# First hand-synchronised version of the whole tower: embedding gather, three interaction layers with a product ring, and the dense MLP

A Trainium2 kernel in raw Bass, reviewed for correctness before it was run.

## The reference

~~~python
import numpy as np
import jax
import jax.numpy as jnp
def _softmax(x, axis=-1):
    return jax.nn.softmax(x, axis=axis)
def _gelu(x):
    return jax.nn.gelu(x, approximate=True)
def _silu(x):
    return jax.nn.silu(x)
def _sigmoid(x):
    return jax.nn.sigmoid(x)
def _layernorm(x, axis=-1, eps=1e-05):
    m = jnp.mean(x, axis=axis, keepdims=True)
    v = jnp.var(x, axis=axis, keepdims=True)
    return (x - m) / jnp.sqrt(v + eps)
def _scatter_add(tgt, idx, src, axis=0):
    return tgt.at[idx].add(src)
def _segment_sum(src, seg, n):
    return jax.ops.segment_sum(src, seg, n)
kernel_name = 'mk_dlrm_tower_d1_rec_r8_9929d6'
def setup_inputs(seed: int=0):
    np.random.seed(seed)
    _w = jnp.asarray
    def _rec_inputs():
        import jax
        import jax.numpy as jnp
        _tk = jax.random.key(seed)
        dense_ctx = jax.random.normal(jax.random.fold_in(_tk, 190), (1024, 16), jnp.float32)
        ids = jnp.stack([jax.random.randint(jax.random.fold_in(_tk, 200 + f), (1024,), 0, v, jnp.int32) for f, v in enumerate([12500, 1250, 125000, 12500, 12500, 12500, 1000, 125000, 125000, 12500, 1000, 1000, 1000, 1000, 1000, 1250, 125000, 1250, 1000, 125000, 125000, 125000, 1000, 1250, 1250, 12500, 1250, 1250, 1000, 1000, 1000, 1250])], axis=1)
        tbl_0 = 0.05 * jax.random.normal(jax.random.fold_in(_tk, 500 + 0), (12500, 32), jnp.float32)
        tbl_1 = 0.05 * jax.random.normal(jax.random.fold_in(_tk, 500 + 1), (1250, 32), jnp.float32)
        tbl_2 = 0.05 * jax.random.normal(jax.random.fold_in(_tk, 500 + 2), (125000, 32), jnp.float32)
        tbl_3 = 0.05 * jax.random.normal(jax.random.fold_in(_tk, 500 + 3), (12500, 32), jnp.float32)
        tbl_4 = 0.05 * jax.random.normal(jax.random.fold_in(_tk, 500 + 4), (12500, 32), jnp.float32)
        tbl_5 = 0.05 * jax.random.normal(jax.random.fold_in(_tk, 500 + 5), (12500, 32), jnp.float32)
        tbl_6 = 0.05 * jax.random.normal(jax.random.fold_in(_tk, 500 + 6), (1000, 32), jnp.float32)
        tbl_7 = 0.05 * jax.random.normal(jax.random.fold_in(_tk, 500 + 7), (125000, 32), jnp.float32)
        tbl_8 = 0.05 * jax.random.normal(jax.random.fold_in(_tk, 500 + 8), (125000, 32), jnp.float32)
        tbl_9 = 0.05 * jax.random.normal(jax.random.fold_in(_tk, 500 + 9), (12500, 32), jnp.float32)
        tbl_10 = 0.05 * jax.random.normal(jax.random.fold_in(_tk, 500 + 10), (1000, 32), jnp.float32)
        tbl_11 = 0.05 * jax.random.normal(jax.random.fold_in(_tk, 500 + 11), (1000, 32), jnp.float32)
        tbl_12 = 0.05 * jax.random.normal(jax.random.fold_in(_tk, 500 + 12), (1000, 32), jnp.float32)
        tbl_13 = 0.05 * jax.random.normal(jax.random.fold_in(_tk, 500 + 13), (1000, 32), jnp.float32)
        tbl_14 = 0.05 * jax.random.normal(jax.random.fold_in(_tk, 500 + 14), (1000, 32), jnp.float32)
        tbl_15 = 0.05 * jax.random.normal(jax.random.fold_in(_tk, 500 + 15), (1250, 32), jnp.float32)
        tbl_16 = 0.05 * jax.random.normal(jax.random.fold_in(_tk, 500 + 16), (125000, 32), jnp.float32)
        tbl_17 = 0.05 * jax.random.normal(jax.random.fold_in(_tk, 500 + 17), (1250, 32), jnp.float32)
        tbl_18 = 0.05 * jax.random.normal(jax.random.fold_in(_tk, 500 + 18), (1000, 32), jnp.float32)
        tbl_19 = 0.05 * jax.random.normal(jax.random.fold_in(_tk, 500 + 19), (125000, 32), jnp.float32)
        tbl_20 = 0.05 * jax.random.normal(jax.random.fold_in(_tk, 500 + 20), (125000, 32), jnp.float32)
        tbl_21 = 0.05 * jax.random.normal(jax.random.fold_in(_tk, 500 + 21), (125000, 32), jnp.float32)
        tbl_22 = 0.05 * jax.random.normal(jax.random.fold_in(_tk, 500 + 22), (1000, 32), jnp.float32)
        tbl_23 = 0.05 * jax.random.normal(jax.random.fold_in(_tk, 500 + 23), (1250, 32), jnp.float32)
        tbl_24 = 0.05 * jax.random.normal(jax.random.fold_in(_tk, 500 + 24), (1250, 32), jnp.float32)
        tbl_25 = 0.05 * jax.random.normal(jax.random.fold_in(_tk, 500 + 25), (12500, 32), jnp.float32)
        tbl_26 = 0.05 * jax.random.normal(jax.random.fold_in(_tk, 500 + 26), (1250, 32), jnp.float32)
        tbl_27 = 0.05 * jax.random.normal(jax.random.fold_in(_tk, 500 + 27), (1250, 32), jnp.float32)
        tbl_28 = 0.05 * jax.random.normal(jax.random.fold_in(_tk, 500 + 28), (1000, 32), jnp.float32)
        tbl_29 = 0.05 * jax.random.normal(jax.random.fold_in(_tk, 500 + 29), (1000, 32), jnp.float32)
        tbl_30 = 0.05 * jax.random.normal(jax.random.fold_in(_tk, 500 + 30), (1000, 32), jnp.float32)
        tbl_31 = 0.05 * jax.random.normal(jax.random.fold_in(_tk, 500 + 31), (1250, 32), jnp.float32)
        _rk = jax.random.fold_in(_tk, 7)
        W_top1 = 0.0830455 * jax.random.normal(jax.random.fold_in(_tk, 801), (145, 512), jnp.float32)
        W_top2 = 0.0441942 * jax.random.normal(jax.random.fold_in(_tk, 802), (512, 256), jnp.float32)
        W_top3 = 0.0625 * jax.random.normal(jax.random.fold_in(_tk, 803), (256, 1), jnp.float32)
        b_top1 = jnp.zeros((512,), jnp.float32)
        b_top2 = jnp.zeros((256,), jnp.float32)
        return (dense_ctx, ids, tbl_0, tbl_1, tbl_2, tbl_3, tbl_4, tbl_5, tbl_6, tbl_7, tbl_8, tbl_9, tbl_10, tbl_11, tbl_12, tbl_13, tbl_14, tbl_15, tbl_16, tbl_17, tbl_18, tbl_19, tbl_20, tbl_21, tbl_22, tbl_23, tbl_24, tbl_25, tbl_26, tbl_27, tbl_28, tbl_29, tbl_30, tbl_31, W_top1, b_top1, W_top2, b_top2, W_top3)
    dense_ctx, ids, tbl_0, tbl_1, tbl_2, tbl_3, tbl_4, tbl_5, tbl_6, tbl_7, tbl_8, tbl_9, tbl_10, tbl_11, tbl_12, tbl_13, tbl_14, tbl_15, tbl_16, tbl_17, tbl_18, tbl_19, tbl_20, tbl_21, tbl_22, tbl_23, tbl_24, tbl_25, tbl_26, tbl_27, tbl_28, tbl_29, tbl_30, tbl_31, W_top1, b_top1, W_top2, b_top2, W_top3 = _rec_inputs()
    def _L0_rec_setup():
        import jax, jax.numpy as jnp
        import numpy as np
        def _cin(x, Ws, bs):
            B, F, D = x.shape
            h = x
            directs = []
            n_layers = len(Ws)
            for i, (W, b) in enumerate(zip(Ws, bs)):
                O = W.shape[0]
                H = h.shape[1]
                z = jnp.einsum('bhd,bmd,ohm->bod', h, x, W.reshape(O, H, F))
                z = jax.nn.relu(z + b[None, :, None])
                if i < n_layers - 1:
                    half = O // 2
                    h, direct = (z[:, :half, :], z[:, half:, :])
                else:
                    direct = z
                directs.append(direct)
            out = jnp.concatenate(directs, axis=1)
            return jnp.sum(out, axis=-1)
        key = jax.random.key(seed)
        ks = jax.random.split(key, 4)
        B, F, D = (256, 32, 32)
        x = jax.random.normal(ks[0], (B, F, D), dtype=jnp.float32)
        W0 = jax.random.normal(ks[1], (128, 32 * F), dtype=jnp.float32) * 0.05
        W1 = jax.random.normal(ks[2], (128, 64 * F), dtype=jnp.float32) * 0.05
        W2 = jax.random.normal(ks[3], (1, 64 * F), dtype=jnp.float32) * 0.05
        return {'x': x, 'W0': W0, 'b0': jnp.zeros((128,), jnp.float32), 'W1': W1, 'b1': jnp.zeros((128,), jnp.float32), 'W2': W2, 'b2': jnp.zeros((1,), jnp.float32)}
    _L0_rec_all = _L0_rec_setup()
    _L0_rec_in = {k: v for k, v in _L0_rec_all.items() if k in ('W0', 'b0', 'W1', 'b1', 'W2', 'b2')}
    del _L0_rec_all
    return {'dense_ctx': dense_ctx, 'ids': ids, 'tbl_0': tbl_0, 'tbl_1': tbl_1, 'tbl_2': tbl_2, 'tbl_3': tbl_3, 'tbl_4': tbl_4, 'tbl_5': tbl_5, 'tbl_6': tbl_6, 'tbl_7': tbl_7, 'tbl_8': tbl_8, 'tbl_9': tbl_9, 'tbl_10': tbl_10, 'tbl_11': tbl_11, 'tbl_12': tbl_12, 'tbl_13': tbl_13, 'tbl_14': tbl_14, 'tbl_15': tbl_15, 'tbl_16': tbl_16, 'tbl_17': tbl_17, 'tbl_18': tbl_18, 'tbl_19': tbl_19, 'tbl_20': tbl_20, 'tbl_21': tbl_21, 'tbl_22': tbl_22, 'tbl_23': tbl_23, 'tbl_24': tbl_24, 'tbl_25': tbl_25, 'tbl_26': tbl_26, 'tbl_27': tbl_27, 'tbl_28': tbl_28, 'tbl_29': tbl_29, 'tbl_30': tbl_30, 'tbl_31': tbl_31, 'W_top1': W_top1, 'b_top1': b_top1, 'W_top2': W_top2, 'b_top2': b_top2, 'W_top3': W_top3, 'L0_rec_W0': _L0_rec_in['W0'], 'L0_rec_b0': _L0_rec_in['b0'], 'L0_rec_W1': _L0_rec_in['W1'], 'L0_rec_b1': _L0_rec_in['b1'], 'L0_rec_W2': _L0_rec_in['W2'], 'L0_rec_b2': _L0_rec_in['b2']}
def reference(dense_ctx, ids, tbl_0, tbl_1, tbl_2, tbl_3, tbl_4, tbl_5, tbl_6, tbl_7, tbl_8, tbl_9, tbl_10, tbl_11, tbl_12, tbl_13, tbl_14, tbl_15, tbl_16, tbl_17, tbl_18, tbl_19, tbl_20, tbl_21, tbl_22, tbl_23, tbl_24, tbl_25, tbl_26, tbl_27, tbl_28, tbl_29, tbl_30, tbl_31, W_top1, b_top1, W_top2, b_top2, W_top3, L0_rec_W0, L0_rec_b0, L0_rec_W1, L0_rec_b1, L0_rec_W2, L0_rec_b2):
    import jax
    import jax.numpy as jnp
    def _L0_rec_ref(x, W0, b0, W1, b1, W2, b2):
        import jax, jax.numpy as jnp
        import numpy as np
        def _cin(x, Ws, bs):
            B, F, D = x.shape
            h = x
            directs = []
            n_layers = len(Ws)
            for i, (W, b) in enumerate(zip(Ws, bs)):
                O = W.shape[0]
                H = h.shape[1]
                z = jnp.einsum('bhd,bmd,ohm->bod', h, x, W.reshape(O, H, F))
                z = jax.nn.relu(z + b[None, :, None])
                if i < n_layers - 1:
                    half = O // 2
                    h, direct = (z[:, :half, :], z[:, half:, :])
                else:
                    direct = z
                directs.append(direct)
            out = jnp.concatenate(directs, axis=1)
            return jnp.sum(out, axis=-1)
        return _cin(x, (W0, W1, W2), (b0, b1, b2))
    e = jnp.stack([tbl_0[ids[:, 0]], tbl_1[ids[:, 1]], tbl_2[ids[:, 2]], tbl_3[ids[:, 3]], tbl_4[ids[:, 4]], tbl_5[ids[:, 5]], tbl_6[ids[:, 6]], tbl_7[ids[:, 7]], tbl_8[ids[:, 8]], tbl_9[ids[:, 9]], tbl_10[ids[:, 10]], tbl_11[ids[:, 11]], tbl_12[ids[:, 12]], tbl_13[ids[:, 13]], tbl_14[ids[:, 14]], tbl_15[ids[:, 15]], tbl_16[ids[:, 16]], tbl_17[ids[:, 17]], tbl_18[ids[:, 18]], tbl_19[ids[:, 19]], tbl_20[ids[:, 20]], tbl_21[ids[:, 21]], tbl_22[ids[:, 22]], tbl_23[ids[:, 23]], tbl_24[ids[:, 24]], tbl_25[ids[:, 25]], tbl_26[ids[:, 26]], tbl_27[ids[:, 27]], tbl_28[ids[:, 28]], tbl_29[ids[:, 29]], tbl_30[ids[:, 30]], tbl_31[ids[:, 31]]], axis=1)
    z = _L0_rec_ref(e, L0_rec_W0, L0_rec_b0, L0_rec_W1, L0_rec_b1, L0_rec_W2, L0_rec_b2)
    z = z.reshape(z.shape[0], -1)
    h = jnp.concatenate([z, dense_ctx], axis=1)
    h = jnp.maximum(h @ W_top1 + b_top1, 0.0)
    h = jnp.maximum(h @ W_top2 + b_top2, 0.0)
    y = h @ W_top3
    return y
_drawn_inputs = setup_inputs
def setup_inputs(seed=0):
    import zlib
    import numpy as np
    out = dict(_drawn_inputs(seed))
    spreads = {'b_top1': (0.0, 2.0),
     'b_top2': (0.0, 0.447),
     'L0_rec_b0': (0.0, 0.1),
     'L0_rec_b1': (0.0, 0.1)}
    factors = {'tbl_0': 8.0,
     'tbl_1': 8.0,
     'tbl_2': 8.0,
     'tbl_3': 8.0,
     'tbl_4': 8.0,
     'tbl_5': 8.0,
     'tbl_6': 8.0,
     'tbl_7': 8.0,
     'tbl_8': 8.0,
     'tbl_9': 8.0,
     'tbl_10': 8.0,
     'tbl_11': 8.0,
     'tbl_12': 8.0,
     'tbl_13': 8.0,
     'tbl_14': 8.0,
     'tbl_15': 8.0,
     'tbl_16': 8.0,
     'tbl_17': 8.0,
     'tbl_18': 8.0,
     'tbl_19': 8.0,
     'tbl_20': 8.0,
     'tbl_21': 8.0,
     'tbl_22': 8.0,
     'tbl_23': 8.0,
     'tbl_24': 8.0,
     'tbl_25': 8.0,
     'tbl_26': 8.0,
     'tbl_27': 8.0,
     'tbl_28': 8.0,
     'tbl_29': 8.0,
     'tbl_30': 8.0,
     'tbl_31': 8.0,
     'L0_rec_W0': 8.0,
     'L0_rec_W1': 3.63,
     'L0_rec_W2': 8.0,
     'dense_ctx': 3.712}
    for name, (base, spread) in spreads.items():
        noise = np.random.default_rng([zlib.crc32(name.encode()), seed]).standard_normal(out[name].shape)
        drawn = base * np.exp(spread * noise) if base else spread * noise
        out[name] = jnp.asarray(drawn.astype(out[name].dtype))
    for name, factor in factors.items():
        out[name] = (out[name] * factor).astype(out[name].dtype)
    return out
~~~

## The kernel

A first version; none has passed the check yet.

The kernel gathers the embeddings in 32 chunks of 32 batch rows and lays each out in DRAM with its field rows doubled, so that cyclic field shifts become plain loads. VectorE forms the pair products in an eight-slot ring and TensorE contracts them. Layer 0 uses the symmetry of x·x to need only shifts 0 to 16, and layer 2 is factored into a projection of x followed by a dot product with the hidden rows. The five engines run separate streams, with four chunks unrolled per loop trip and semaphore targets computed from the chunk number. A three-layer MLP on the pooled features finishes the job and reuses two of the large buffers.

~~~python
from contextlib import ExitStack
import concourse.bass as bass
from concourse import mybir
F32 = mybir.dt.float32
I32 = mybir.dt.int32
ALU = mybir.AluOpType
ACT = mybir.ActivationFunctionType
AX_X = mybir.AxisListType.X
P = 128
BANK = 512
BATCH, FIELDS, DIM = 1024, 32, 32
HID = 64
CHUNK = 1024
ROWS = CHUNK // DIM
CHUNKS = BATCH * DIM // CHUNK
QUADS = P // FIELDS
PART = CHUNK // QUADS
GATHERS = PART // DIM
ROLLS = 4
H_ROLL = 16
UNROLL = 4
RING = 8
T0, T1 = ROLLS, ROLLS * ROLLS
DENSE = 16
TOP1, TOP2 = 512, 256
M1, M2 = TOP1 // P, TOP2 // P
def x_shift(quad, b):
    return ROLLS * quad + b
def first0(c):
    return (c - 1) * (T0 + T1) + T0 if not isinstance(c, int) or c > 0 else 0
def first1(c):
    last = isinstance(c, int) and c == CHUNKS - 1
    return c * (T0 + T1) + T0 + (0 if last else T0)
def build_tower(nc, gather_ids, row_base, table, w0, w0_swapped, w1, w2, b0, b1, b2,
                dense_t, wt1a, wt1b, bt1, wt2, bt2, wt3, out):
    with ExitStack() as ctx:
        def sb(name, shape, dt=F32):
            return ctx.enter_context(nc.sbuf_tensor(name, shape, dt))
        def psum(name, cols):
            return ctx.enter_context(nc.psum_tensor(name, [P, cols], F32))
        def sem(name):
            return ctx.enter_context(nc.semaphore(name))
        x_dram = nc.dram_tensor("x_dram", [CHUNKS, 2, FIELDS, CHUNK], F32).ap()
        w0_sb = sb("w0_sb", [P, T0 + QUADS, P])
        w0_swap = sb("w0_swap", [P, T0 + QUADS, P])
        w1_sb = sb("w1_sb", [P, T1, P])
        w2_sb = sb("w2_sb", [P, QUADS, HID])
        b0_sb = sb("b0_sb", [P, 1])
        b1_sb = sb("b1_sb", [P, 1])
        b2_sb = sb("b2_sb", [P, 1])
        half_ones = sb("half_ones", [P, FIELDS])
        wt1a_sb = sb("wt1a_sb", [P, TOP1])
        wt1b_sb = sb("wt1b_sb", [1 + DENSE, TOP1])
        wt2_sb = sb("wt2_sb", [P, M1, TOP2])
        wt3_sb = sb("wt3_sb", [P, M2])
        bt1_sb = sb("bt1_sb", [P, M1])
        bt2_sb = sb("bt2_sb", [P, M2])
        ids_sb = sb("ids_sb", [P, CHUNKS * GATHERS], I32)
        base_sb = sb("base_sb", [P, UNROLL * GATHERS], I32)
        rows_sb = sb("rows_sb", [P, UNROLL * GATHERS], I32)
        gathered = sb("gathered", [P, UNROLL, PART])
        x_part = sb("x_part", [P, 2, PART])
        x_part16 = sb("x_part16", [P, 2, PART])
        x_base = sb("x_base", [P, 2, CHUNK])
        x_roll = sb("x_roll", [P, 2, ROLLS, CHUNK])
        h_roll = sb("h_roll", [P, 2, ROLLS, CHUNK])
        pairs16 = sb("pairs16", [P, 2, PART])
        prod = sb("prod", [P, RING, CHUNK])
        direct = sb("direct", [P, 2, CHUNK])
        h2 = sb("h2", [P, 2, BANK])
        h2v = sb("h2v", [P, UNROLL, BANK])
        z2_sb = sb("z2_sb", [P, BANK])
        z2_sum = sb("z2_sum", [P, CHUNKS // UNROLL * (BANK // DIM)])
        top_a = sb("top_a", [P, BATCH])
        top_b = sb("top_b", [1 + DENSE, BATCH])
        mlp1 = h_roll[:, 0, :, :]
        mlp2 = x_roll[:, 0, 0:M2, :]
        y_sb = sb("y_sb", [1, BATCH])
        z0_ps = psum("z0_ps", CHUNK)
        z1_ps = psum("z1_ps", CHUNK)
        v_ps = psum("v_ps", BANK)
        z2_ps = psum("z2_ps", BANK)
        mlp_ps = psum("mlp_ps", 2 * BANK)
        ids_loaded = sem("ids_loaded")
        rows_made = sem("rows_made")
        gather_done = [sem(f"gather_done{u}") for u in range(UNROLL)]
        x_stored = [sem(f"x_stored{s}") for s in range(2)]
        x_base_loaded = [sem(f"x_base_loaded{s}") for s in range(2)]
        x_roll_loaded = [[sem(f"x_roll_loaded{s}_{b}") for b in range(ROLLS)] for s in range(2)]
        w0_loaded = sem("w0_loaded")
        w1_loaded = sem("w1_loaded")
        biases_loaded = sem("biases_loaded")
        mlp_loaded = sem("mlp_loaded")
        w0_ready = sem("w0_ready")
        ones_zeroed = sem("ones_zeroed")
        ones_ready = sem("ones_ready")
        pairs16_ready = sem("pairs16_ready")
        prod_ready = sem("prod_ready")
        prod_used = sem("prod_used")
        z0_done = sem("z0_done")
        z1_done = sem("z1_done")
        v_done = sem("v_done")
        z2_done = sem("z2_done")
        h1_ready = sem("h1_ready")
        h1_rolled = [sem(f"h1_rolled{s}") for s in range(2)]
        direct0_ready = sem("direct0_ready")
        direct1_ready = sem("direct1_ready")
        h2_ready = sem("h2_ready")
        h2v_ready = sem("h2v_ready")
        direct_summed = sem("direct_summed")
        z2_relu = sem("z2_relu")
        z2_summed = sem("z2_summed")
        z2_row = sem("z2_row")
        mlp_done = sem("mlp_done")
        mlp_relu = sem("mlp_relu")
        y_ready = sem("y_ready")
        y_stored = sem("y_stored")
        def wait(eng, s, value):
            if not isinstance(value, int) or value > 0:
                eng.wait_ge(s, value)
        def settled(eng, value):
            return value if isinstance(value, int) else eng.snap(eng.to_reg(value))
        def over_chunks(eng, step, tail_chunks=0):
            for u in range(UNROLL):
                step(u, u)
            with eng.Fori(1, CHUNKS // UNROLL - 1) as group:
                for u in range(UNROLL):
                    step(group * UNROLL + u, u)
            for u in range(UNROLL):
                step(CHUNKS - UNROLL + u, u)
        def is_last(c):
            return isinstance(c, int) and c == CHUNKS - 1
        block = ctx.enter_context(nc.Block())
        @block.gpsimd
        def _(pool):
            pool.dma_start(ids_sb[:, :], gather_ids).then_inc(ids_loaded, 16)
            pool.dma_start(base_sb[:, :], row_base).then_inc(ids_loaded, 16)
            nc.gpsimd.memset(half_ones[:, :], 0.0).then_inc(ones_zeroed, 1)
            pool.wait_ge(ones_zeroed, 1)
            nc.gpsimd.memset(half_ones[0:HID, 0:1], 1.0).then_inc(ones_ready, 1)
            nc.gpsimd.memset(half_ones[HID:P, 1:2], 1.0).then_inc(ones_ready, 1)
            pool.wait_ge(ids_loaded, 32)
            pool.wait_ge(ones_ready, 2)
            def gather_group(group):
                cols = UNROLL * GATHERS
                made = settled(pool, group + 1)
                for u in range(UNROLL):
                    wait(pool, gather_done[u], 16 * GATHERS * group)
                    if not isinstance(group, int):
                        pool.wait_ge(x_stored[u % 2], 16 * (group * UNROLL + u - UNROLL - u % 2 + 2))
                nc.gpsimd.tensor_tensor(rows_sb[:, :], ids_sb[:, bass.ds(group * cols, cols)], base_sb[:, :],
                                        ALU.add).then_inc(rows_made, 1)
                pool.wait_ge(ids_loaded, 32)
                pool.wait_ge(rows_made, made)
                for u in range(UNROLL):
                    for g in range(GATHERS):
                        col = u * GATHERS + g
                        nc.gpsimd.indirect_dma_start(
                            gathered[:, u, g * DIM:(g + 1) * DIM], None, table,
                            bass.IndirectOffsetOnAxis(ap=rows_sb[:, col:col + 1], axis=0),
                        ).then_inc(gather_done[u], 16)
            gather_group(0)
            with pool.Fori(1, CHUNKS // UNROLL) as group:
                gather_group(group)
        @block.sync
        def _(sp):
            def store_x(c, u):
                at = c * (2 * FIELDS * CHUNK)
                sp.wait_ge(gather_done[u], 16 * GATHERS * ((c - u) // UNROLL + 1) if isinstance(c, int)
                           else (c - u) * (16 * GATHERS // UNROLL) + 16 * GATHERS)
                for copy in range(2):
                    to = bass.AP(x_dram.tensor, at + copy * (FIELDS * CHUNK),
                                 [[PART, QUADS], [CHUNK, FIELDS], [1, PART]])
                    sp.dma_start(to, gathered[:, u, :]).then_inc(x_stored[u % 2], 16)
            def load_x(c, u):
                s = u % 2
                at = c * (2 * FIELDS * CHUNK)
                reuses = not isinstance(c, int) or c > 1
                stored = settled(sp, 16 * (c - s + 2))
                if reuses:
                    before = settled(sp, c - 1)
                    products0_before = settled(sp, first0(c - 2) + T0)
                    products1_before = [settled(sp, first1(c - 2) + ROLLS * (b + 1)) for b in range(ROLLS)]
                sp.wait_ge(x_stored[s], stored)
                if reuses:
                    sp.wait_ge(v_done, before)
                    sp.wait_ge(pairs16_ready, before)
                    sp.wait_ge(prod_ready, products0_before)
                sp.dma_start(x_base[:, s, :], bass.AP(x_dram.tensor, at, [[0, QUADS], [CHUNK, FIELDS], [1, CHUNK]])
                             ).then_inc(x_base_loaded[s], 16)
                sp.dma_start(x_part[:, s, :], bass.AP(x_dram.tensor, at,
                                                      [[PART, QUADS], [CHUNK, FIELDS], [1, PART]])
                             ).then_inc(x_base_loaded[s], 16)
                sp.dma_start(x_part16[:, s, :], bass.AP(x_dram.tensor, at + FIELDS // 2 * CHUNK,
                                                        [[PART, QUADS], [CHUNK, FIELDS], [1, PART]])
                             ).then_inc(x_base_loaded[s], 16)
                for b in range(ROLLS):
                    if reuses:
                        sp.wait_ge(prod_ready, products1_before[b])
                    src = bass.AP(x_dram.tensor, at + x_shift(0, b) * CHUNK,
                                  [[x_shift(1, 0) * CHUNK, QUADS], [CHUNK, FIELDS], [1, CHUNK]])
                    sp.dma_start(x_roll[:, s, b, :], src).then_inc(x_roll_loaded[s][b], 16)
            store_x(0, 0)
            def step(c, u):
                if not is_last(c):
                    store_x(c + 1, (u + 1) % UNROLL)
                load_x(c, u)
            over_chunks(sp, step)
        @block.vector
        def _(dve):
            dve.wait_ge(w0_loaded, 32)
            nc.vector.tensor_tensor(w0_sb[:, :, :], w0_sb[:, :, :], w0_swap[:, :, :], ALU.add).then_inc(w0_ready, 1)
            def product(n, slot, in0, in1):
                wait(dve, prod_used, n - RING + 1)
                nc.vector.tensor_tensor(prod[:, slot, :], in0, in1, ALU.mult).then_inc(prod_ready, 1)
            def products0(c, u):
                s = u % 2
                slot = 0 if isinstance(c, int) and c == 0 else (first0(u) if u else first0(UNROLL)) % RING
                dve.wait_ge(x_base_loaded[s], (c - s + 2) * 24)
                wait(dve, z0_done, c - 1)
                nc.vector.tensor_tensor(pairs16[:, s, :], x_part[:, s, :], x_part16[:, s, :], ALU.mult
                                        ).then_inc(pairs16_ready, 1)
                for b in range(ROLLS):
                    dve.wait_ge(x_roll_loaded[s][b], (c - s + 2) * 8)
                    product(first0(c) + b, (slot + b) % RING, x_base[:, s, :], x_roll[:, s, b, :])
            def layer2(c, u):
                dve.wait_ge(v_done, c + 1)
                dve.wait_ge(h2_ready, 2 * (c + 1))
                if not isinstance(c, int) or c >= UNROLL:
                    dve.wait_ge(z2_done, z2_group(c, u))
                nc.vector.tensor_tensor(h2v[:, u, :], v_ps[:, :], h2[:, u % 2, :], ALU.mult).then_inc(h2v_ready, 1)
            def sum_direct(c, u):
                dve.wait_ge(direct0_ready, c + 1)
                dve.wait_ge(direct1_ready, c + 1)
                nc.vector.tensor_reduce(top_a[:, bass.ds(c * ROWS, ROWS)],
                                        direct[:, u % 2, :].rearrange("p (r d) -> p r d", d=DIM),
                                        AX_X, ALU.add).then_inc(direct_summed, 1)
            def z2_group(c, u):
                return (c - u) // UNROLL if isinstance(c, int) else group_of[0]
            def sum_z2(group):
                dve.wait_ge(z2_relu, group + 1)
                cols = BANK // DIM
                nc.vector.tensor_reduce(z2_sum[:, bass.ds(group * cols, cols)],
                                        z2_sb[:, :].rearrange("p (r d) -> p r d", d=DIM),
                                        AX_X, ALU.add).then_inc(z2_summed, 1)
            def products1(c, u):
                s = u % 2
                slot = (first1(u) + (T0 if is_last(c) else 0)) % RING
                if is_last(c):
                    slot = first1(c) % RING
                dve.wait_ge(h1_ready, 2 * (c + 1))
                dve.wait_ge(h1_rolled[s], (c - s + 2) * (16 * (ROLLS - 1)))
                for b in range(ROLLS):
                    for a in range(ROLLS):
                        i = b * ROLLS + a
                        product(first1(c) + i, (slot + i) % RING, h_roll[:, s, a, :], x_roll[:, s, b, :])
                        if i == 6 and (not isinstance(c, int) or c > 0):
                            layer2(c - 1, (u - 1) % UNROLL)
                            sum_direct(c - 1, (u - 1) % UNROLL)
                        if i == T1 - 1 and u == 1 and (not isinstance(c, int) or c > UNROLL):
                            sum_z2(z2_group(c, u) - 1)
            group_of = [None]
            def step(c, u):
                if not is_last(c):
                    products0(c + 1, (u + 1) % UNROLL)
                products1(c, u)
            products0(0, 0)
            for u in range(UNROLL):
                step(u, u)
            with dve.Fori(1, CHUNKS // UNROLL - 1) as group:
                for u in range(UNROLL):
                    group_of[0] = group - 1 if u == 0 else group
                    c = group * UNROLL + u
                    if u == 1:
                        step_group = group
                    step(c, u)
            for u in range(UNROLL):
                step(CHUNKS - UNROLL + u, u)
            layer2(CHUNKS - 1, UNROLL - 1)
            sum_direct(CHUNKS - 1, UNROLL - 1)
            sum_z2(CHUNKS // UNROLL - 1)
        @block.tensor
        def _(pe):
            def mm(*args, **kw):
                return nc.tensor.matmul(*args, **kw)
            def accumulate(ps, n, slot, weights, start, stop):
                pe.wait_ge(prod_ready, n + 1)
                for j in range(CHUNK // BANK):
                    cols = slice(j * BANK, (j + 1) * BANK)
                    last = mm(ps[:, cols], weights, prod[:, slot, cols], start=start, stop=stop)
                last.then_inc(prod_used, 1)
                return last
            def layer0(c, u):
                s = u % 2
                slot = 0 if isinstance(c, int) and c == 0 else (first0(u) if u else first0(UNROLL)) % RING
                wait(pe, h1_ready, 2 * c)
                wait(pe, direct0_ready, c)
                accumulate(z0_ps, first0(c), slot, w0_sb[:, 0, :], True, False)
                pe.wait_ge(pairs16_ready, c + 1)
                for q in range(QUADS):
                    mm(z0_ps[:, q * PART:(q + 1) * PART], w0_sb[:, T0 + q, :], pairs16[:, s, :],
                       start=False, stop=False)
                for b in range(1, ROLLS):
                    accumulate(z0_ps, first0(c) + b, (slot + b) % RING, w0_sb[:, b, :], False, b == ROLLS - 1)
                pe.drain().then_inc(z0_done, 1)
            def layer2_v(c, u):
                wait(pe, h2v_ready, c)
                for q in range(QUADS):
                    half, at = divmod(q * PART, BANK)
                    last = mm(v_ps[half * HID:(half + 1) * HID, at:at + PART], w2_sb[:, q, :],
                              x_part[:, u % 2, :], start=True, stop=True)
                last.then_inc(v_done, 1)
            def layer2_sum(h2v_count, z2_relu_count):
                pe.wait_ge(h2v_ready, h2v_count)
                wait(pe, z2_relu, z2_relu_count)
                for u in range(UNROLL):
                    last = mm(z2_ps[FIELDS * u:FIELDS * (u + 1), :], half_ones[:, :], h2v[:, u, :],
                              start=True, stop=True)
                last.then_inc(z2_done, 1)
            def layer1(c, u, group):
                slot = first1(c) % RING if is_last(c) else first1(u) % RING
                wait(pe, h2_ready, 2 * c)
                wait(pe, direct1_ready, c)
                for i in range(T1):
                    last = accumulate(z1_ps, first1(c) + i, (slot + i) % RING, w1_sb[:, i, :], i == 0, i == T1 - 1)
                    if i == 4:
                        layer2_v(c, u)
                    if i == 11 and u == 0 and (not isinstance(c, int) or c > 0):
                        layer2_sum(c, group - 1)
                pe.drain().then_inc(z1_done, 1)
            def step(c, u, group):
                if not is_last(c):
                    layer0(c + 1, (u + 1) % UNROLL)
                layer1(c, u, group)
            pe.wait_ge(w0_ready, 1)
            layer0(0, 0)
            pe.wait_ge(w1_loaded, 32)
            pe.wait_ge(ones_ready, 2)
            for u in range(UNROLL):
                step(u, u, 0)
            with pe.Fori(1, CHUNKS // UNROLL - 1) as group:
                for u in range(UNROLL):
                    step(group * UNROLL + u, u, group)
            for u in range(UNROLL):
                step(CHUNKS - UNROLL + u, u, CHUNKS // UNROLL - 1)
            layer2_sum(CHUNKS, CHUNKS // UNROLL - 1)
            pe.wait_ge(mlp_loaded, 16 * 7)
            pe.wait_ge(direct_summed, CHUNKS)
            pe.wait_ge(z2_row, 16 * 2 * UNROLL)
            n = 0
            halves = BATCH // BANK
            for j in range(halves):
                for m in range(M1):
                    wait(pe, mlp_relu, n - 1)
                    to = mlp_ps[:, n % 2 * BANK:(n % 2 + 1) * BANK]
                    cols = slice(j * BANK, (j + 1) * BANK)
                    mm(to, wt1a_sb[:, m * P:(m + 1) * P], top_a[:, cols], start=True, stop=False)
                    mm(to, wt1b_sb[:, m * P:(m + 1) * P], top_b[:, cols], start=False, stop=True
                       ).then_inc(mlp_done, 1)
                    n += 1
            for j in range(halves):
                pe.wait_ge(mlp_relu, (j + 1) * M1)
                for m in range(M2):
                    wait(pe, mlp_relu, n - 1)
                    for k in range(M1):
                        last = mm(mlp_ps[:, n % 2 * BANK:(n % 2 + 1) * BANK], wt2_sb[:, k, m * P:(m + 1) * P],
                                  mlp1[:, k, j * BANK:(j + 1) * BANK], start=k == 0, stop=k == M1 - 1)
                    last.then_inc(mlp_done, 1)
                    n += 1
            for j in range(halves):
                pe.wait_ge(mlp_relu, halves * M1 + (j + 1) * M2)
                wait(pe, mlp_relu, n - 1)
                for k in range(M2):
                    last = mm(mlp_ps[0:1, n % 2 * BANK:(n % 2 + 1) * BANK], wt3_sb[:, k:k + 1],
                              mlp2[:, k, j * BANK:(j + 1) * BANK], start=k == 0, stop=k == M2 - 1)
                last.then_inc(mlp_done, 1)
                n += 1
        @block.scalar
        def _(act):
            act.dma_start(w0_sb[:, :, :], w0).then_inc(w0_loaded, 16)
            act.dma_start(w0_swap[:, :, :], w0_swapped).then_inc(w0_loaded, 16)
            act.dma_start(b0_sb[:, :], b0).then_inc(biases_loaded, 16)
            act.dma_start(b1_sb[:, :], b1).then_inc(biases_loaded, 16)
            act.dma_start(b2_sb[:, :], b2).then_inc(biases_loaded, 16)
            act.dma_start(w1_sb[:, :, :], w1).then_inc(w1_loaded, 16)
            act.dma_start(w2_sb[:, :, :], w2).then_inc(w1_loaded, 16)
            act.dma_start(wt1a_sb[:, :], wt1a).then_inc(mlp_loaded, 16)
            act.dma_start(wt1b_sb[:, :], wt1b).then_inc(mlp_loaded, 16)
            act.dma_start(wt2_sb[:, :, :], wt2).then_inc(mlp_loaded, 16)
            act.dma_start(wt3_sb[:, :], wt3).then_inc(mlp_loaded, 16)
            act.dma_start(bt1_sb[:, :], bt1).then_inc(mlp_loaded, 16)
            act.dma_start(bt2_sb[:, :], bt2).then_inc(mlp_loaded, 16)
            act.dma_start(top_b[1:1 + DENSE, :], dense_t).then_inc(mlp_loaded, 16)
            def relu0(c, u):
                s = u % 2
                act.wait_ge(z0_done, c + 1)
                if not isinstance(c, int) or c > 1:
                    act.wait_ge(prod_ready, first1(c - 2) + T1)
                for half in range(2):
                    nc.scalar.activation(h_roll[half * HID:(half + 1) * HID, s, 0, :], z0_ps[0:HID, :], ACT.Relu,
                                         bias=b0_sb[0:HID, :]).then_inc(h1_ready, 1)
                wait(act, direct_summed, c - 1)
                nc.scalar.activation(direct[0:HID, s, :], z0_ps[HID:P, :], ACT.Relu,
                                     bias=b0_sb[HID:P, :]).then_inc(direct0_ready, 1)
                act.wait_ge(h1_ready, 2 * (c + 1))
                for a in range(1, ROLLS):
                    r = H_ROLL * a
                    act.dma_start(h_roll[0:P - r, s, a, :], h_roll[r:P, s, 0, :]).then_inc(h1_rolled[s], 16)
                    act.dma_start(h_roll[P - r:P, s, a, :], h_roll[0:r, s, 0, :]).then_inc(h1_rolled[s], 16)
            def relu1(c, u):
                s = u % 2
                act.wait_ge(z1_done, c + 1)
                wait(act, h2v_ready, c - 1)
                for half in range(2):
                    nc.scalar.activation(h2[half * HID:(half + 1) * HID, s, :],
                                         z1_ps[0:HID, half * BANK:(half + 1) * BANK], ACT.Relu,
                                         bias=b1_sb[0:HID, :]).then_inc(h2_ready, 1)
                nc.scalar.activation(direct[HID:P, s, :], z1_ps[HID:P, :], ACT.Relu,
                                     bias=b1_sb[HID:P, :]).then_inc(direct1_ready, 1)
            def relu2(done, summed):
                act.wait_ge(z2_done, done)
                wait(act, z2_summed, summed)
                nc.scalar.activation(z2_sb[:, :], z2_ps[:, :], ACT.Relu, bias=b2_sb[:, :]).then_inc(z2_relu, 1)
            def step(c, u, group):
                if not is_last(c):
                    relu0(c + 1, (u + 1) % UNROLL)
                if u == 0 and (not isinstance(c, int) or c > 0):
                    relu2(group, group - 1)
                relu1(c, u)
            act.wait_ge(biases_loaded, 48)
            relu0(0, 0)
            for u in range(UNROLL):
                step(u, u, 0)
            with act.Fori(1, CHUNKS // UNROLL - 1) as group:
                for u in range(UNROLL):
                    step(group * UNROLL + u, u, group)
            for u in range(UNROLL):
                step(CHUNKS - UNROLL + u, u, CHUNKS // UNROLL - 1)
            relu2(CHUNKS // UNROLL, CHUNKS // UNROLL - 1)
            act.wait_ge(z2_summed, CHUNKS // UNROLL)
            row = top_b[0:1, :].rearrange("p (g u h r) -> p u h g r", u=UNROLL, h=2, r=BANK // DIM)
            for u in range(UNROLL):
                for half in range(2):
                    p = FIELDS * u + half
                    act.dma_start(row[:, u, half, :, :],
                                  z2_sum[p:p + 1, :].rearrange("p (g r) -> p g r", r=BANK // DIM)
                                  ).then_inc(z2_row, 16)
            act.wait_ge(mlp_loaded, 16 * 7)
            act.wait_ge(prod_ready, first1(CHUNKS - 1) + T1)
            n = 0
            halves = BATCH // BANK
            for j in range(halves):
                for m in range(M1):
                    act.wait_ge(mlp_done, n + 1)
                    nc.scalar.activation(mlp1[:, m, j * BANK:(j + 1) * BANK],
                                         mlp_ps[:, n % 2 * BANK:(n % 2 + 1) * BANK], ACT.Relu,
                                         bias=bt1_sb[:, m:m + 1]).then_inc(mlp_relu, 1)
                    n += 1
            for j in range(halves):
                for m in range(M2):
                    act.wait_ge(mlp_done, n + 1)
                    nc.scalar.activation(mlp2[:, m, j * BANK:(j + 1) * BANK],
                                         mlp_ps[:, n % 2 * BANK:(n % 2 + 1) * BANK], ACT.Relu,
                                         bias=bt2_sb[:, m:m + 1]).then_inc(mlp_relu, 1)
                    n += 1
            for j in range(halves):
                act.wait_ge(mlp_done, n + 1)
                nc.scalar.copy(y_sb[:, j * BANK:(j + 1) * BANK],
                               mlp_ps[0:1, n % 2 * BANK:(n % 2 + 1) * BANK]).then_inc(y_ready, 1)
                n += 1
            act.wait_ge(y_ready, halves)
            act.dma_start(out.rearrange("b o -> o b"), y_sb[:, :]).then_inc(y_stored, 16)
            act.wait_ge(y_stored, 16)
def lay_out(inputs):
    import numpy as np
    a = {k: np.asarray(v) for k, v in inputs.items()}
    tables = [a[f"tbl_{f}"] for f in range(FIELDS)]
    first_row = np.cumsum([0] + [t.shape[0] for t in tables[:-1]]).astype(np.int32)
    r = np.arange(P)
    quad, i = r // FIELDS, r % FIELDS
    arrays = {"table": np.concatenate(tables, axis=0)}
    arrays["gather_ids"] = a["ids"].reshape(CHUNKS, QUADS, GATHERS, FIELDS).transpose(1, 3, 0, 2).reshape(P, -1)
    arrays["row_base"] = np.repeat(first_row[i][:, None], UNROLL * GATHERS, axis=1)
    w0 = a["L0_rec_W0"].reshape(P, FIELDS, FIELDS)
    w0_tiles = np.zeros((P, T0 + QUADS, P), w0.dtype)
    w0_swapped = np.zeros_like(w0_tiles)
    for b in range(ROLLS):
        j = (i + x_shift(quad, b)) % FIELDS
        w0_tiles[:, b, :] = w0[:, i, j].T
        keep = r[i != j]
        w0_swapped[keep, b, :] = w0[:, j[keep], i[keep]].T
    low = np.arange(FIELDS // 2)
    for q in range(QUADS):
        w0_tiles[q * FIELDS + low, T0 + q, :] = w0[:, low, low + FIELDS // 2].T
        w0_swapped[q * FIELDS + low, T0 + q, :] = w0[:, low + FIELDS // 2, low].T
    arrays["w0"], arrays["w0_swapped"] = w0_tiles, w0_swapped
    w1 = a["L0_rec_W1"].reshape(P, HID, FIELDS)
    arrays["w1"] = np.stack([w1[:, (r + H_ROLL * k) % HID, (i + x_shift(quad, b)) % FIELDS].T
                             for b in range(ROLLS) for k in range(ROLLS)], axis=1)
    w2 = a["L0_rec_W2"].reshape(HID, FIELDS)
    w2_tiles = np.zeros((P, QUADS, HID), w2.dtype)
    for q in range(QUADS):
        w2_tiles[q * FIELDS:(q + 1) * FIELDS, q, :] = w2.T
    arrays["w2"] = w2_tiles
    arrays["b0"], arrays["b1"] = a["L0_rec_b0"][:, None], a["L0_rec_b1"][:, None]
    arrays["b2"] = np.repeat(a["L0_rec_b2"][:, None], P, axis=0)
    arrays["dense_t"] = a["dense_ctx"].T
    arrays["wt1a"], arrays["wt1b"] = a["W_top1"][:P], a["W_top1"][P:]
    arrays["bt1"] = a["b_top1"].reshape(M1, P).T
    arrays["wt2"] = a["W_top2"].reshape(M1, P, TOP2).transpose(1, 0, 2)
    arrays["bt2"] = a["b_top2"].reshape(M2, P).T
    arrays["wt3"] = a["W_top3"].reshape(M2, P).T
    return {k: np.ascontiguousarray(v) for k, v in arrays.items()}
_ORDER = ["gather_ids", "row_base", "table", "w0", "w0_swapped", "w1", "w2", "b0", "b1", "b2",
          "dense_t", "wt1a", "wt1b", "bt1", "wt2", "bt2", "wt3"]
def kernel(**inputs):
    import numpy as _np
    import concourse.bacc as _bacc
    from concourse import mybir as _mybir
    from concourse.bass_utils import run_bass_kernel_spmd as _run
    nc = _bacc.Bacc("TRN2", target_bir_lowering=False, num_devices=1)
    laid = lay_out(inputs)
    arrays, args = {}, []
    for name in _ORDER:
        arrays[f"in_{name}"] = laid[name]
        args.append(nc.dram_tensor(f"in_{name}", laid[name].shape, _mybir.dt.from_np(laid[name].dtype),
                                   kind="ExternalInput").ap())
    out = nc.dram_tensor("out_y", (BATCH, 1), _mybir.dt.from_np(_np.dtype("float32")), kind="ExternalOutput").ap()
    build_tower(nc, *args, out)
    r = _run(nc, [arrays], core_ids=[0])
    return r.results[0]["out_y"]
~~~

## The check

The check is the build for the chip, then a run in the instruction-level simulator with its race detector on. The run must end, and the outputs must be finite and agree with the reference within bounds. The ways it can end:

A. it passes
B. a data race: two accesses to the same memory (SBUF, PSUM or DRAM) that nothing orders, a PSUM bank conflict among them
C. a semaphore race: a wait that different increments can meet, or an increment or clear that is not ordered with a wait and can change what the wait sees
D. deadlock or hang: instructions wait on each other for ever, whether the build finds the cycle, the simulator stops, or the run times out
E. NaN or inf turns up in an output or on the way
F. wrong values: finite, but they differ from the reference by more than the check allows
G. a read of memory that was never written or still holds another tile's data, or an access out of bounds
H. the build refuses the kernel: no space, an operand or instruction that the hardware rules do not allow, or a check of the builder such as low-precision accumulation
I. the chip stops the program with an error

## The review, before the run

**Product ring.** DVE emits products0(0), then products0(c+1) followed by products1(c). The numbers run 0–3, 4–7, 8–23, 24–27, 28–43, and the last chunk starts at 624. `first0` and `first1` give exactly these, and PE consumes in the same order. A group of four chunks advances n by 80, a multiple of 8, so slots taken from `u` hold on every trip. Reuse waits on `prod_used` at n-7, which is the matmul of n-8.

**Gather and store.** `rows_sb` is rewritten only after every earlier gather has finished. `gathered[:, u]` waits on `x_stored`: for group 1 the targets are 32, 32, 64, 64, matching two stores per chunk. SP waits for chunk c's stores before it issues those of c+2, so one semaphore never mixes two chunks.

**Loads.** `x_base_loaded` gains 48 per chunk against `(c - s + 2) * 24`. Each roll gains 16 against `* 8`. Overwriting `x_part` waits on `v_done` and `pairs16_ready`. `x_base` waits on the layer-0 products, and each roll waits on its own four layer-1 products. The highest DRAM row read is 47 of 64.

**PSUM.** The tensors use 2+2+1+1+2 = 8 banks. `z0_ps` is rewritten after `h1_ready` and `direct0_ready`, and `z1_ps` after `h2_ready` and `direct1_ready`. `v_ps` waits on `h2v_ready`, and `z2_ps` on `z2_relu`. The MLP alternates banks behind `mlp_relu >= n - 1`. Every accumulation opens with start=True in each bank. The repeated starts in `v_ps` clear only written-bits, as the Trainium skill's PSUM page states, and nothing accumulates there.

**Hidden and direct buffers.** `h_roll` waits for the products of c-2, which already imply that the six roll copies landed (96 per chunk). `direct[HID:P]` has no wait of its own in `relu1`. It is covered because `relu0(c)` ran earlier on ACT with `direct_summed >= c-1`. `h2` waits on `h2v_ready >= c-1`, and `h2v` on the previous group's `z2_done`. `group_of` is group-1 at u=0, which is right because that call handles the previous chunk.

**Deadlock.** PE stops after i=4 for `h2v_ready >= c`. DVE reaches that `layer2` after i=6, and eight slots allow it to run to i=12. `relu0(c+1)` needs `sum_direct(c-1)`, which depends on `relu1(c-1)`, already issued on ACT. `relu2` at u=0 needs PE's i=11 of the same chunk, which does not need `relu1` of that chunk. No cycle is found.

**Mathematics.** Shifts 4·quad+b cover 0–15, and shift 16 uses the low half only. The swap weights skip the diagonal. For layer 1, h=(r+16a)%64 and x=(i+4q+b)%32 reach all 2048 pairs once, and the weight index matches i=b·4+a. The z2 row maps p=32u+half and column 16g+r onto batch 128g+32u+16·half+r.

**Tail.** Seven MLP loads give 112 and eight row copies give 128. `mlp1` and `mlp2` overlay slot 0 only after `prod_ready` reaches 640. All 17 rows of `top_b` and all 128 of `z2_ps` are written.

**Space.** SBUF use is about 175 KiB per partition, under the roughly 208 KiB usable.

**Least trust.** The builder's rules are less certain than the schedule. `z2_ps[FIELDS * u:FIELDS * (u + 1), :]` starts a matmul output at partition 96 with no tile position given. The Trainium skill's TensorE page lists 96 as a legal start, but whether the builder derives it unaided is not visible in the code. The DMAs pair a [4, 32, n] DRAM pattern with a [128, n] tile, which needs the builder to match unequal shapes. Many register-valued waits sit in one loop body. The `drain` increments for `z0_done` and `z1_done` must also count as matmul completion; the skill's PSUM page supports that.

A 55%, B 8%, C 6%, D 5%, E 1%, F 4%, G 3%, H 16%, I 2%

Forecast: A

## The result

The version passed the check.

## Why

The version passed, so the build accepted it, the run ended with no reported race, and the output met the bounds. No earlier try or run with a part left out is shown. The reasons below are read from the code.

**Product ring.** DVE and PE both number products as products0(0), then products0(c+1) before products1(c). `wait(dve, prod_used, n - RING + 1)` holds product n until the matmuls of n-8 have finished. A group of four chunks advances n by 80, a multiple of 8, so slots derived from `u` hold on every trip. The last chunk has no following products0, so it starts at 624 and not 628. `first1` and the `is_last` slot lines both carry that exception. Left out of both of DVE's slot lines but kept in `first1`, it would have DVE write slot 4 where PE, if correct, reads slot 0.

**The i == 6 placement.** PE stops after i=4 at `wait(pe, h2v_ready, c)`. It has then released five products of the chunk, so DVE can run as far as i=12. `if i == 6` puts `layer2` inside that reach. Placed after i=13 it would deadlock: DVE would wait for `prod_used` from i=5, and PE would wait for `h2v_ready`.

**Group offset.** At u=0, DVE's `layer2` handles chunk 4g-1, which belongs to group g-1. `group_of[0] = group - 1 if u == 0 else group` makes it wait for `z2_done >= g-1`. With plain `group` it would wait for g. PE raises that only after `layer2_sum` sees `h2v_ready >= 4g`, and this same `layer2` supplies the 4g-th increment. Neither could move.

**x_part read by PE.** `layer2_v` has no wait on `x_base_loaded`. DVE waits for the full load before its products, and PE has already waited on `prod_ready` for the same chunk, so the load is ordered through DVE. Overwriting is held by `sp.wait_ge(v_done, before)` for PE's read and `sp.wait_ge(pairs16_ready, before)` for DVE's.

**direct[HID:P].** `relu1` has no wait on `direct_summed`. `relu0(c)` ran earlier on ACT with `wait(act, direct_summed, c - 1)`, so `sum_direct(c-2)` has finished with that slot. The order cannot be reversed: `relu1(c)` waits for `z1_done >= c+1`, which needs the hidden rows that `relu0(c)` writes.

**DMA semaphores.** In step(c), SP issues store_x(c+1) and then waits for chunk c's stores in load_x(c). The stores of c+2 come one step later, so `x_stored[s]` never counts two chunks in flight. The targets match: 32 per chunk for stores, 48 for the three base loads, 96 for the six hidden rolls.

**PSUM.** The five tensors fill exactly eight banks. `z0_ps` gets a start in each of its two banks before the quarter-width shift-16 matmuls add to it. `pe.drain().then_inc(z0_done, 1)` publishes it only after PE is idle.

**Index algebra.** Modulo 16, m-h equals 4·quad+b, which fixes quad and b. Then i is fixed modulo 32 and a modulo 4, so layer 1 covers all 2048 pairs once. Layer 0 takes shifts 0 to 15 plus half of shift 16, with the diagonal excluded from the swapped weights.

**Not settled.** The error margin is not shown, and none of the slips above was run. The pass shows that the build took the output at partition 96 and the [4, 32, n] DRAM patterns; it does not show by which rule.

## On a chip

The simulator pass does not show how the dense completion increments from several engines behave on silicon; the VectorE page of the Trainium skill warns of a trn2 fault in which high-rate increments from one engine can deadlock another. Whether this kernel reaches such a rate is not shown, and neither its speed nor its numerical result on a chip was measured.

## The review in hindsight

The forecast was right. The step that decided it was the deadlock paragraph: it set PE's stop after i=4 against DVE's reach of i=12 and found `layer2` at i=6 inside that window. The second strong step was asking what covers `direct[HID:P]` and finding the guard in the earlier `relu0` on the same engine.

One real gap remains. The review lists what guards the overwriting of `x_part`, but it never says what orders PE's first read of it in `layer2_v`, which has no load wait. The answer runs through DVE's `x_base_loaded` wait and `prod_ready`, and it could have been stated from the code.

The `group_of` offset was called right with a reason but without its consequence; working it out shows that the other value deadlocks. The 16% on H went to builder rules that the printed code cannot decide, and it was flagged as such.

## What to carry to other kernels

When an engine reads a buffer without waiting on its load, trace the chain through another engine's wait and increment, and check that the reader waits on that increment for the same trip. When a consumer stops in mid-stream for a side result, count how far the ring lets the producer run and check that the side result is issued within that reach. When an unrolled step handles the previous trip's data, recompute its group number at the wrap, because a target one too high can wait on its own increment.
